# A change to a kernel

A Trainium2 kernel in Tile for eight cores. Each change is traced through the code before it is run; then its result is given, and at the end why.

## The reference

~~~python
import numpy as np
import jax
import jax.numpy as jnp
def _softmax(x, axis=-1):
    return jax.nn.softmax(x, axis=axis)
def _gelu(x):
    return jax.nn.gelu(x, approximate=True)
def _silu(x):
    return jax.nn.silu(x)
def _sigmoid(x):
    return jax.nn.sigmoid(x)
def _layernorm(x, axis=-1, eps=1e-05):
    m = jnp.mean(x, axis=axis, keepdims=True)
    v = jnp.var(x, axis=axis, keepdims=True)
    return (x - m) / jnp.sqrt(v + eps)
def _scatter_add(tgt, idx, src, axis=0):
    return tgt.at[idx].add(src)
def _segment_sum(src, seg, n):
    return jax.ops.segment_sum(src, seg, n)
kernel_name = 'mk_adj_ffn_d1_adj_r2_8df035'
def setup_float32(seed: int=0):
    np.random.seed(seed)
    _w = jnp.asarray
    def _rec_inputs():
        import jax
        import jax.numpy as jnp
        _gk = jax.random.key(0)
        x = 4.136e-05 + 0.9999 * jax.random.normal(jax.random.fold_in(_gk, 1), (4096, 256), jnp.float32)
        _a = jax.random.bernoulli(jax.random.fold_in(_gk, 2), 0.000488281, (4096, 4096))
        _a = jnp.logical_or(_a, jnp.swapaxes(_a, -1, -2))
        _a = jnp.logical_or(_a, jnp.eye(4096, dtype=bool))
        _af = _a.astype(jnp.float32)
        adj = _af
        return (x, adj)
    x, adj = _rec_inputs()
    def _L0_gnn_setup():
        import jax, jax.numpy as jnp
        import numpy as np
        N = 8192
        D_IN = 256
        D_OUT = 256
        AVG_DEG = 32.0
        key = jax.random.key(0)
        k1, k2, k3, k4 = jax.random.split(key, 4)
        p = AVG_DEG / N
        adjacency = (jax.random.uniform(k1, (N, N)) < p).astype(jnp.float32)
        adjacency = jnp.maximum(adjacency, adjacency.T)
        node_degree = jnp.sum(adjacency, axis=1, keepdims=True) + 1.0
        x = jax.random.normal(k2, (N, D_IN), dtype=jnp.float32)
        W = jax.random.normal(k3, (D_IN, D_OUT), dtype=jnp.float32) * (1.0 / np.sqrt(D_IN))
        b = jax.random.normal(k4, (D_OUT,), dtype=jnp.float32) * 0.01
        return {'x': x, 'adjacency': adjacency, 'node_degree': node_degree, 'W': W, 'b': b}
    _L0_gnn_all = _L0_gnn_setup()
    _L0_gnn_in = {k: v for k, v in _L0_gnn_all.items() if k in ('W', 'b')}
    del _L0_gnn_all
    def _L0_ffn_setup():
        import jax, jax.numpy as jnp
        import numpy as np
        IN_DIM = 256
        HID = 512
        E = 16
        TOPK = 2
        key = jax.random.key(0)
        ks = jax.random.split(key, 8)
        s = 0.02
        x = jax.random.normal(ks[0], (4, 1024, IN_DIM), dtype=jnp.float32)
        Wr = jax.random.normal(ks[1], (IN_DIM, E), dtype=jnp.float32) * s
        br = jnp.zeros((E,), dtype=jnp.float32)
        W1 = jax.random.normal(ks[2], (E, IN_DIM, HID), dtype=jnp.float32) * s
        b1 = jnp.zeros((E, HID), dtype=jnp.float32)
        W2 = jax.random.normal(ks[3], (E, HID, IN_DIM), dtype=jnp.float32) * s
        b2 = jnp.zeros((E, IN_DIM), dtype=jnp.float32)
        return {'x': x, 'Wr': Wr, 'br': br, 'W1': W1, 'b1': b1, 'W2': W2, 'b2': b2}
    _L0_ffn_all = _L0_ffn_setup()
    _L0_ffn_in = {k: v for k, v in _L0_ffn_all.items() if k in ('Wr', 'br', 'W1', 'b1', 'W2', 'b2')}
    del _L0_ffn_all
    return {'x': x, 'adj': adj, 'L0_gnn_W': _L0_gnn_in['W'], 'L0_gnn_b': _L0_gnn_in['b'], 'L0_ffn_Wr': _L0_ffn_in['Wr'], 'L0_ffn_br': _L0_ffn_in['br'], 'L0_ffn_W1': _L0_ffn_in['W1'], 'L0_ffn_b1': _L0_ffn_in['b1'], 'L0_ffn_W2': _L0_ffn_in['W2'], 'L0_ffn_b2': _L0_ffn_in['b2']}
def reference_float32(x, adj, L0_gnn_W, L0_gnn_b, L0_ffn_Wr, L0_ffn_br, L0_ffn_W1, L0_ffn_b1, L0_ffn_W2, L0_ffn_b2):
    import jax
    import jax.numpy as jnp
    def _L0_gnn_ref(x, adjacency, node_degree, W, b):
        import jax, jax.numpy as jnp
        import numpy as np
        N = 8192
        D_IN = 256
        D_OUT = 256
        AVG_DEG = 32.0
        n = adjacency.shape[0]
        a_hat = adjacency + jnp.eye(n, dtype=adjacency.dtype)
        dinv = jax.lax.rsqrt(node_degree)
        a_norm = dinv * a_hat * dinv
        pooled = a_norm @ x + x
        return jax.nn.relu(pooled @ W + b)
    def _L0_ffn_ref(x, Wr, br, W1, b1, W2, b2):
        import jax, jax.numpy as jnp
        import numpy as np
        IN_DIM = 256
        HID = 512
        E = 16
        TOPK = 2
        token_shape = x.shape[:-1]
        xf = x.reshape(-1, x.shape[-1])
        T = xf.shape[0]
        logits = xf @ Wr + br
        probs = jax.nn.softmax(logits, axis=-1)
        topk_w, topk_idx = jax.lax.top_k(probs, TOPK)
        topk_w = topk_w / jnp.maximum(topk_w.sum(-1, keepdims=True), 1e-09)
        combine = jnp.zeros((T, E), dtype=xf.dtype).at[jnp.arange(T)[:, None], topk_idx].add(topk_w)
        y = jnp.zeros_like(xf)
        for e in range(E):
            h = jax.nn.gelu(xf @ W1[e] + b1[e], approximate=False)
            o = h @ W2[e] + b2[e]
            y = y + combine[:, e:e + 1] * o
        y = xf + y
        return y.reshape(*token_shape, IN_DIM)
    deg = jnp.maximum((adj != 0).astype(jnp.float32).sum(-1), 1.0)
    x = x + _L0_gnn_ref(_layernorm(x, axis=-1), adj, deg[..., None], L0_gnn_W, L0_gnn_b)
    x = x + _L0_ffn_ref(_layernorm(x, axis=-1)[None], L0_ffn_Wr, L0_ffn_br, L0_ffn_W1, L0_ffn_b1, L0_ffn_W2, L0_ffn_b2)[0]
    return x
_drawn_inputs = setup_float32
def setup_float32(seed=0):
    import zlib
    import numpy as np
    out = dict(_drawn_inputs(seed))
    spreads = {'L0_ffn_br': (0.0, 0.287), 'L0_ffn_b1': (0.0, 0.8), 'L0_ffn_b2': (0.0, 0.272)}
    factors = {'L0_gnn_b': 8.0}
    for name, (base, spread) in spreads.items():
        noise = np.random.default_rng([zlib.crc32(name.encode()), seed]).standard_normal(out[name].shape)
        drawn = base * np.exp(spread * noise) if base else spread * noise
        out[name] = jnp.asarray(drawn.astype(out[name].dtype))
    for name, factor in factors.items():
        out[name] = (out[name] * factor).astype(out[name].dtype)
    return out
def setup_inputs():
    return {k: jnp.asarray(v).astype(jnp.bfloat16) for k, v in setup_float32(0).items()}
def reference(**inputs):
    out = reference_float32(**{k: v.astype(jnp.float32) for k, v in inputs.items()})
    return jax.tree.map(lambda v: v.astype(jnp.bfloat16), out)
~~~

## The kernel

This version passes the check below. Lines that stand in the diff are not repeated here, as marked.

~~~python
import concourse.bass as bass
import concourse.tile as tile
from concourse import mybir
from concourse.masks import make_identity
ALU = mybir.AluOpType
ACTF = mybir.ActivationFunctionType
BF = mybir.dt.bfloat16
FP16 = mybir.dt.float16
F32 = mybir.dt.float32
I32 = mybir.dt.int32
U32 = mybir.dt.uint32
U16 = mybir.dt.uint16
AX = mybir.AxisListType
PSUM = bass.MemoryType.PSUM
RG = [list(range(8))]
def input_shard_spec():
    s = ("core_a", "core_b", "hbm")
    return {"adj": (s, None)}
def kernel(tc, ins, outs):
    nc = tc.nc
    x, adj = ins["x"], ins["adj"]
    W, b = ins["L0_gnn_W"], ins["L0_gnn_b"]
    Wr, br = ins["L0_ffn_Wr"], ins["L0_ffn_br"]
    W1, b1, W2, b2 = ins["L0_ffn_W1"], ins["L0_ffn_b1"], ins["L0_ffn_W2"], ins["L0_ffn_b2"]
    out = outs[0]
    V, S, G, T = nc.vector, nc.scalar, nc.gpsimd, nc.tensor
    pid = nc.partition_id()
    SP = [mybir.EngineType.SP]
# ... lines 29 to 38 stand in the diff
        Wrsb = sb.tile([128, 2, 16], BF, name="Wrsb")
        bbc = sb.tile([128, 256], BF, name="bbc")
        brbc = sb.tile([128, 16], BF, name="brbc")
        b1sb = sb.tile([16, 512], BF, name="b1sb")
        b2sb = sb.tile([16, 256], BF, name="b2sb")
        nc.scalar.dma_start(out=Wsb[:], in_=W[:, :].rearrange("(r p) d -> p r d", p=128))
        nc.scalar.dma_start(out=Wrsb[:], in_=Wr[:, :].rearrange("(r p) e -> p r e", p=128))
        nc.scalar.dma_start(out=bbc[:], in_=b[:].partition_broadcast(128))
# ... lines 47 to 53 stand in the diff
        V.memset(ones[:], 1.0)
        zeros = sb.tile([128, 512], BF, name="zeros")
        V.memset(zeros[:], 0.0)
        epst = sb.tile([128, 1], F32, name="epst")
        V.memset(epst[:], 1e-5)
        tri = sb.tile([128, 128], BF, name="tri")
        G.affine_select(out=tri[:], in_=ones[:], compare_op=ALU.is_gt, fill=0.0, base=0,
                        pattern=[[1, 128]], channel_multiplier=-1)
        def iota(shape, dt, pattern, base=0, cm=0, nm=""):
            t = sb.tile(shape, dt, name=nm)
            G.iota(t[:], pattern=pattern, base=base, channel_multiplier=cm, allow_small_or_imprecise_dtypes=True)
            return t
        ie16 = iota([128, 16], F32, [[1, 16]], nm="ie16")
        it64 = iota([128, 64], FP16, [[1, 64]], base=1, nm="it64")
        itov = iota([128, NOV * 64], FP16, [[1, NOV * 64]], base=1, nm="itov")
        it512 = iota([128, 512], FP16, [[1, 512]], nm="it512")
        ipart = iota([128, 1], F32, [[0, 1]], cm=1, nm="ipart")
        thr = iota([128, 7], F32, [[64, 7]], base=64, nm="thr")
        kk = iota([128, 16], F32, [[1, 16]], nm="kk")
        vals = sb.tile([128, 4, 5], BF, name="vals")
        G.iota(vals[:, :, 0:1], pattern=[[0, 4], [0, 1]], base=0, channel_multiplier=1, allow_small_or_imprecise_dtypes=True)
        G.iota(vals[:, :, 1:2], pattern=[[128, 4], [0, 1]], base=0, channel_multiplier=0, allow_small_or_imprecise_dtypes=True)
# ... lines 76 to 82 stand in the diff
        zb = sb.tile([128, 4, 256], F32, name="zb")
        dinv = sb.tile([128, 4], F32, name="dinv")
        Ma = sb.tile([128, 4, 16], BF, name="Ma")
        oh1 = sb.tile([128, 4, 16], F32, name="oh1")
        lg = sb.tile([128, 4, 16], F32, name="lg")
        mx = sb.tile([128, 4, 8], F32, name="mx")
        mif = sb.tile([128, 4, 2], F32, name="mif")
        R1 = sb.tile([128, 4, 16], FP16, name="R1")
        Pst = sb.tile([128, 4, 1024], BF, name="Pst")
        b1T = sb.tile([128, 4, 16], F32, name="b1T")
        cbT = sb.tile([16, 4, 128], BF, name="cbT")
        def ln_coef(mv, n, nm):
            sd = wk.tile([128, n], F32, name="sd" + nm)
            rs = wk.tile([128, n], F32, name="rs" + nm, bufs=4)
            nmr = wk.tile([128, n], F32, name="nmr" + nm, bufs=4)
            S.activation(sd[:], mv[:, :, 1], ACTF.Sqrt, bias=epst[:], scale=1.0)
# ... lines 99 to 115 stand in the diff
                    st = wk.tile([128, 6], F32, name="st", bufs=4)
                    V.bn_stats(st[:], src[:, k, :])
                    V.bn_aggr(mv[:, k, :], st[:])
                rs, nmr = ln_coef(mv, n, "a")
                for k in range(n):
                    if engs[k] == "S":
                        S.activation(dst[:, k, :], src[:, k, :], ACTF.Identity, bias=nmr[:, k:k + 1], scale=rs[:, k:k + 1])
                    elif engs[k] == "G":
# ... lines 124 to 164 stand in the diff
                V.tensor_scalar(dg[:], degp[:, it:it + 1], 1.0, None, op0=ALU.max)
                V.reciprocal(dinv[:, it:it + 1], dg[:])
                z = wk.tile([128, 256], F32, name="z")
                V.scalar_tensor_tensor(z[:], zp[:], dinv[:, it:it + 1], zb[:, it, :], op0=ALU.mult, op1=ALU.add)
                x1 = wk.tile([128, 256], F32, name="x1")
                V.scalar_tensor_tensor(x1[:], z[:], 0.0, xo[:, it, :], op0=ALU.max, op1=ALU.add)
                st = wk.tile([128, 6], F32, name="st", bufs=4)
                V.bn_stats(st[:], x1[:])
                mv = wk.tile([128, 1, 2], F32, name="mvb")
                V.bn_aggr(mv[:, 0, :], st[:])
                rs, nm = ln_coef(mv, 1, "b")
# ... lines 176 to 187 stand in the diff
                V.max(mx[:, it, :], lg[:, it, :])
                mi = wk.tile([128, 8], U32, name="mi")
                V.max_index(mi[:], mx[:, it, :], lg[:, it, :])
# ... lines 191 to 214 stand in the diff
            V.tensor_tensor(cmp[:], cp[:].unsqueeze(2).to_broadcast([128, 16, 7]),
                            thr[:].unsqueeze(1).to_broadcast([128, 16, 7]), op=ALU.is_gt)
            nov = sb.tile([128, 16], F32, name="nov")
            V.reduce_sum(nov[:], cmp[:], axis=AX.X)
            inc_ = sb.tile([128, 16], F32, name="inc_")
            z16 = sb.tile([128, 16], F32, name="z16")
            V.memset(z16[:], 0.0)
            V.tensor_tensor_scan(inc_[:], nov[:], z16[:], 0.0, op0=ALU.add, op1=ALU.add)
            ekc = wk.tile([128, 16, 16], F32, name="ekc")
            V.tensor_tensor(ekc[:], inc_[:].unsqueeze(1).to_broadcast([128, 16, 16]),
                            kk[:].unsqueeze(2).to_broadcast([128, 16, 16]), op=ALU.is_le)
            ek = sb.tile([128, 16], F32, name="ek")
            V.reduce_sum(ek[:], ekc[:], axis=AX.X)
            V.tensor_scalar(ek[:], ek[:], 15.0, None, op0=ALU.min)
            eki = sb.tile([128, 16], I32, name="eki")
            V.tensor_copy(eki[:], ek[:])
            obm = sb.tile([128, 16], F32, name="obm")
            V.tensor_tensor(obm[:], inc_[:], nov[:], op=ALU.subtract)
            V.tensor_scalar(obm[:], obm[:], 64.0, -64.0, op0=ALU.mult, op1=ALU.add)
            av = sb.tile([128, 4, 16], F32, name="av")
            V.tensor_tensor(av[:], R1[:], obm[:].unsqueeze(1).to_broadcast([128, 4, 16]), op=ALU.add)
            V.scalar_tensor_tensor(av[:], R1[:], 64.0, av[:], op0=ALU.is_gt, op1=ALU.mult)
            a1 = sb.tile([128, 4, 16], F32, name="a1")
            V.tensor_tensor(a1[:], av[:], oh1[:], op=ALU.mult)
            q = sb.tile([128, 2, 4], F32, name="q")
            V.reduce_sum(q[:, 0, :], a1[:], axis=AX.X)
            qa = sb.tile([128, 4], F32, name="qa")
            V.reduce_sum(qa[:], av[:], axis=AX.X)
            V.tensor_tensor(q[:, 1, :], qa[:], q[:, 0, :], op=ALU.subtract)
            nlg = sb.tile([128, 4, 16], F32, name="nlg")
# ... lines 245 to 250 stand in the diff
            V.tensor_tensor(sel[:], ex[:], Ma[:], op=ALU.mult)
            sm = sb.tile([128, 4], F32, name="sm_")
            V.reduce_sum(sm[:], sel[:], axis=AX.X)
            den = sb.tile([128, 4], F32, name="den")
            V.scalar_tensor_tensor(den[:], Z[:], 1e-9, sm[:], op0=ALU.mult, op1=ALU.max)
            rd = sb.tile([128, 4], F32, name="rd")
            V.reciprocal(rd[:], den[:])
            cb = sb.tile([128, 4, 16], BF, name="cb")
            V.tensor_tensor(cb[:], sel[:], rd[:].unsqueeze(2).to_broadcast([128, 4, 16]), op=ALU.mult)
            w2 = sb.tile([128, 4], F32, name="w2")
            V.scalar_tensor_tensor(w2[:], sm[:], -1.0, rd[:], op0=ALU.add, op1=ALU.mult)
# ... lines 262 to 356 stand in the diff
                P1 = wk.tile([128, NOV * 64], BF, name="P1")
                V.tensor_scalar(P1[:], itov[:], q[:, 0, it:it + 1], None, op0=ALU.is_equal)
                P2 = wk.tile([128, NOV * 64], BF, name="P2")
                V.tensor_scalar(P2[:], itov[:], q[:, 1, it:it + 1], None, op0=ALU.is_equal)
# ... lines 361 to 367 stand in the diff
            eso = sb.tile([128, 8], F32, name="eso")
            e2 = ek[:].rearrange("p (g t) -> p g t", t=2)
            V.tensor_copy(eso[0:64, :], e2[0:64, :, 0])
# ... lines 371 to 385 stand in the diff
~~~

## The check

Each version is built for the chip and then run in the instruction-level simulator with its race detector on. The run must end, and the outputs must be finite and agree with the reference within bounds. A version can fail by a data race, a semaphore race, a deadlock, NaN or inf, wrong values, a read of memory that it has not written, or a refusal by the build. The simulator fills memory that was never written with NaN and refuses most reads of bytes that still belong to an earlier tile. Tile gives a tile its slot at its first write; tiles of one tag take their slots in the order in which the code first writes them, while other ready work may be reordered; a deadlock over slots is found when the kernel is built.

## Change 1, to the kernel above

~~~diff
--- before.py
+++ after.py
@@ -29,10 +29,7 @@
     NOV = 15
     with tc.sbuf_pool(name="sb", bufs=1) as sb, tc.tile_pool(name="wk", bufs=2) as wk:
         xo = sb.tile([128, 4, 256], BF, name="xo")
-        xr = sb.tile([128, 32, 256], BF, name="xr")
-        for c in range(8):
-            nc.sync.dma_start(out=xr[:, c * 4:(c + 1) * 4, :],
-                              in_=x[c * 512:(c + 1) * 512, :].rearrange("(t p) d -> p t d", p=128))
+        nc.scalar.dma_start(out=xo[:], in_=x[bass.ds(pid * 512, 512), :].rearrange("(t p) d -> p t d", p=128))
         W1sb = [sb.tile([128, 2, 512], BF, name=f"W1_{e}") for e in range(16)]
         W2sb = [sb.tile([128, 4, 256], BF, name=f"W2_{e}") for e in range(16)]
         Wsb = sb.tile([128, 2, 256], BF, name="Wsb")
@@ -47,7 +44,6 @@
         nc.scalar.dma_start(out=brbc[:], in_=br[:].partition_broadcast(128))
         nc.scalar.dma_start(out=b1sb[:], in_=b1[:, :])
         nc.scalar.dma_start(out=b2sb[:], in_=b2[:, :])
-        nc.scalar.dma_start(out=xo[:], in_=x[bass.ds(pid * 512, 512), :].rearrange("(t p) d -> p t d", p=128))
         ident = sb.tile([128, 128], BF, name="ident")
         make_identity(nc, ident[:])
         ones = sb.tile([128, 128], BF, name="ones")
@@ -76,7 +72,6 @@
         ess = sb.tile([128, 8], F32, name="ess")
         G.iota(ess[0:64, :], pattern=[[2, 8]], base=0, channel_multiplier=0, allow_small_or_imprecise_dtypes=True)
         G.iota(ess[64:128, :], pattern=[[2, 8]], base=1, channel_multiplier=0, allow_small_or_imprecise_dtypes=True)
-        xn = sb.tile([128, 32, 256], BF, name="xn")
         xno = sb.tile([128, 4, 256], BF, name="xno")
         h2a = sb.tile([128, 4, 256], BF, name="h2a")
         xb = sb.tile([128, 4, 256], F32, name="xb")
@@ -99,17 +94,38 @@
             V.reciprocal(rs[:], sd[:])
             V.scalar_tensor_tensor(nmr[:], mv[:, :, 0], -1.0, rs[:], op0=ALU.mult, op1=ALU.mult)
             return rs, nmr
-        with tc.tile_pool(name="fr", bufs=1) as fr, tc.tile_pool(name="pp", bufs=2, space=PSUM) as pp:
+        with tc.tile_pool(name="pp", bufs=1, space=PSUM) as pp:
+          with tc.tile_pool(name="fr", bufs=1) as fr:
+            xr = fr.tile([128, 32, 256], BF, name="xr")
+            xn = fr.tile([128, 32, 256], BF, name="xn")
             AT = [fr.tile([128, 32, 128], BF, name=f"AT{i}") for i in range(4)]
-            for it in range(4):
-                for c in range(2):
-                    nc.sync.dma_start_transpose(out=AT[it][:, c * 16:(c + 1) * 16, :],
-                                                in_=adj[it * 128:(it + 1) * 128, c * 2048:(c + 1) * 2048])
+            def ldx(c):
+                nc.sync.dma_start(out=xr[:, c * 4:(c + 1) * 4, :],
+                                  in_=x[c * 512:(c + 1) * 512, :].rearrange("(t p) d -> p t d", p=128))
+            def ldA(it, c):
+                nc.sync.dma_start_transpose(out=AT[it][:, c * 16:(c + 1) * 16, :],
+                                            in_=adj[it * 128:(it + 1) * 128, c * 2048:(c + 1) * 2048])
+            for c in range(4):
+                ldx(c)
+            ldA(0, 0)
+            ldx(4)
+            ldx(5)
+            ldA(1, 0)
+            ldx(6)
+            ldx(7)
+            ldA(2, 0)
+            ldA(3, 0)
+            for it in range(4):
+                ldA(it, 1)
             for e in range(16):
                 nc.sync.dma_start(out=W1sb[e][:], in_=W1[e, :, :].rearrange("(r p) h -> p r h", p=128))
                 nc.sync.dma_start(out=W2sb[e][:], in_=W2[e, :, :].rearrange("(r p) h -> p r h", p=128))
-            degp = pp.tile([128, 4], F32, name="degp", bufs=1)
+            degp = pp.tile([128, 4], F32, name="x")
             T.matmul(degp[:], zeros[:, 0:128], zeros[:, 0:4], start=True, stop=False, skip_group_check=True)
+            wu = pp.tile([128, 512], F32, name="tp")
+            for c in range(4):
+                for k in range(4):
+                    T.matmul(wu[:], zeros[:, 0:128], xr[:, c * 4:c * 4 + 2, :].rearrange("p t d -> p (t d)"), start=True, stop=True)
             def ln1(src, dst, n, engs):
                 mv = wk.tile([128, n, 2], F32, name="mv", bufs=3)
                 for k in range(n):
@@ -124,41 +140,43 @@
                         G.tensor_scalar(dst[:, k, :], src[:, k, :], rs[:, k:k + 1], nmr[:, k:k + 1], op0=ALU.mult, op1=ALU.add)
                     else:
                         V.tensor_scalar(dst[:, k, :], src[:, k, :], rs[:, k:k + 1], nmr[:, k:k + 1], op0=ALU.mult, op1=ALU.add)
+            ln1(xo, xno, 4, "VVSS")
             for c in range(8):
                 ln1(xr[:, c * 4:(c + 1) * 4, :], xn[:, c * 4:(c + 1) * 4, :], 4, "SGSG")
-            ln1(xo, xno, 4, "SGSG")
             def pre(it):
-                xoT = pp.tile([128, 2, 128], BF, name="sm")
+                xoT = pp.tile([128, 2, 128], BF, name="sm", bufs=2)
                 for d in range(2):
                     T.transpose(xoT[:, d, :], xno[:, it, d * 128:(d + 1) * 128], ident[:])
                 xoTs = wk.tile([128, 2, 128], BF, name="xoTs")
                 S.copy(xoTs[:], xoT[:])
-                zw = pp.tile([128, 256], F32, name="zp")
+                zw = pp.tile([128, 256], F32, name="zp", bufs=2)
                 for d in range(2):
                     T.matmul(zw[:], xoTs[:, d, :], Wsb[:, d, :], start=d == 0, stop=d == 1)
                 V.tensor_tensor(zb[:, it, :], zw[:], bbc[:], op=ALU.add)
-            def agg(it):
-                pl = pp.tile([128, 2, 128], F32, name="pl")
-                T.matmul(pl[:].rearrange("p a b -> p (a b)"), zeros[:, 0:128], zeros[:, 0:256], start=True, stop=False,
+            plt = [pp.tile([128, 2, 2, 128], F32, name="pl", bufs=2) for _ in range(2)]
+            for i in range(2):
+                T.matmul(plt[i][:].rearrange("p a b c -> p (a b c)"), zeros[:, 0:128], zeros[:], start=True, stop=False,
                          skip_group_check=True)
-                for c in range(2):
-                    nz = fr.tile([128, 16, 128], BF, name="nz", bufs=2)
-                    V.tensor_scalar(nz[:], AT[it][:, c * 16:(c + 1) * 16, :], 0.0, None, op0=ALU.not_equal)
-                    for k in range(16):
-                        jt = c * 16 + k
-                        for d in range(2):
-                            T.matmul(pl[:, d, :], xn[:, jt, d * 128:(d + 1) * 128], AT[it][:, jt, :], start=False,
-                                     stop=False, skip_group_check=True)
-                        T.matmul(degp[:, it:it + 1], nz[:, k, :], ones[:, 0:1], start=False, stop=False,
+            def agg(it, c):
+                pl = plt[it // 2][:, it % 2, :, :]
+                nz = fr.tile([128, 16, 128], BF, name="nz", bufs=2)
+                V.tensor_scalar(nz[:], AT[it][:, c * 16:(c + 1) * 16, :], 0.0, None, op0=ALU.not_equal)
+                for k in range(16):
+                    jt = c * 16 + k
+                    for d in range(2):
+                        T.matmul(pl[:, d, :], xn[:, jt, d * 128:(d + 1) * 128], AT[it][:, jt, :], start=False,
+                                 stop=c == 1 and k == 15, skip_group_check=True)
+                    T.matmul(degp[:, it:it + 1], nz[:, k, :], ones[:, 0:1], start=False, stop=c == 1 and k == 15,
+                             skip_group_check=True)
+                if c == 0:
+                    for d in range(2):
+                        T.matmul(pl[:, d, :], xno[:, it, d * 128:(d + 1) * 128], ident[:], start=False, stop=False,
                                  skip_group_check=True)
-                for d in range(2):
-                    T.matmul(pl[:, d, :], xno[:, it, d * 128:(d + 1) * 128], ident[:], start=False, stop=d == 1,
-                             skip_group_check=True)
                 return pl
             def post(it, pl):
                 plT = wk.tile([128, 2, 128], BF, name="plT")
                 S.copy(plT[:], pl[:])
-                zp = pp.tile([128, 256], F32, name="zp")
+                zp = pp.tile([128, 256], F32, name="zp", bufs=2)
                 for d in range(2):
                     T.matmul(zp[:], plT[:, d, :], Wsb[:, d, :], start=d == 0, stop=d == 1)
                 dg = wk.tile([128, 1], F32, name="dg")
@@ -176,12 +194,12 @@
                 h2 = h2a[:, it, :]
                 V.tensor_scalar(h2, x1[:], rs[:], nm[:], op0=ALU.mult, op1=ALU.add)
                 G.tensor_tensor(xb[:, it, :], x1[:], h2, op=ALU.add)
-                tp = pp.tile([128, 2, 128], BF, name="sm")
+                tp = pp.tile([128, 2, 128], BF, name="sm", bufs=2)
                 for r in range(2):
                     T.transpose(tp[:, r, :], h2[:, r * 128:(r + 1) * 128], ident[:])
                 h2T = wk.tile([128, 2, 128], BF, name="h2T")
                 S.copy(h2T[:], tp[:])
-                lp = pp.tile([128, 16], F32, name="sm")
+                lp = pp.tile([128, 16], F32, name="sm", bufs=2)
                 for r in range(2):
                     T.matmul(lp[:], h2T[:, r, :], Wrsb[:, r, :], start=r == 0, stop=r == 1)
                 V.tensor_tensor(lg[:, it, :], lp[:], brbc[:], op=ALU.add)
@@ -191,24 +209,109 @@
                 V.tensor_copy(mif[:, it, :], mi[:, 0:2])
                 V.tensor_scalar(oh1[:, it, :], ie16[:], mif[:, it, 0:1], None, op0=ALU.is_equal)
                 V.scalar_tensor_tensor(Ma[:, it, :], ie16[:], mif[:, it, 1:2], oh1[:, it, :], op0=ALU.is_equal, op1=ALU.add)
-                rk = pp.tile([128, 16], F32, name="sm")
+                rk = pp.tile([128, 16], F32, name="tp")
                 T.matmul(rk[:], tri[:], Ma[:, it, :], start=True, stop=it == 0)
                 for j in range(it):
                     T.matmul(rk[:], ones[:], Ma[:, j, :], start=False, stop=j == it - 1)
                 V.scalar_tensor_tensor(R1[:, it, :], rk[:], 1.0, Ma[:, it, :], op0=ALU.add, op1=ALU.mult)
-                V.tensor_tensor(Pst[:, it, :].rearrange("p (e s) -> p e s", e=16),
-                                it64[:].unsqueeze(1).to_broadcast([128, 16, 64]),
-                                R1[:, it, :].unsqueeze(2).to_broadcast([128, 16, 64]), op=ALU.is_equal)
-            pls = []
-            for it in range(4):
-                pl = agg(it)
-                pre(it)
-                post(it, pl)
-            bt = pp.tile([128, 4, 16], BF, name="sm")
+                ne = 4 if it == 3 else 16
+                for e in range(0, 16, ne):
+                    V.tensor_tensor(Pst[:, it, e * 64:(e + ne) * 64].rearrange("p (e s) -> p e s", e=ne),
+                                    it64[:].unsqueeze(1).to_broadcast([128, ne, 64]),
+                                    R1[:, it, e:e + ne].unsqueeze(2).to_broadcast([128, ne, 64]), op=ALU.is_equal)
+            bt = pp.tile([128, 4, 16], BF, name="tp")
             for m in range(4):
                 T.transpose(bt[:, m, :], b1sb[:, m * 128:(m + 1) * 128], ident[0:16, 0:16])
             S.copy(b1T[:], bt[:])
-            cp = pp.tile([128, 16], F32, name="sm")
+            for it in range(4):
+                pre(it)
+            for it in range(4):
+                agg(it, 0)
+            for it in range(4):
+                post(it, agg(it, 1))
+          with tc.tile_pool(name="stg", bufs=1, reuse_waits="tile") as sg:
+            every = sg.tile([128, 32, 256], BF, name="every")
+            Pov = sg.tile([128, 4, NOV * 64], BF, name="Pov")
+            Wk = [(sg.tile([128, 2, 512], BF, name=f"w1k{k}"), sg.tile([128, 4, 256], BF, name=f"w2k{k}")) for k in range(10)] \
+                + [(W1sb[k], W2sb[k]) for k in range(NOV - 10)]
+            tiles = [(W1sb[e], W2sb[e]) for e in range(16)] + Wk
+            acc = [pp.tile([128, 2, 256], F32, name="pl", bufs=2) for i in range(2)]
+            for i in range(2):
+                T.matmul(acc[i][:].rearrange("p a b -> p (a b)"), zeros[:, 0:128], zeros[:], start=True, stop=False,
+                         skip_group_check=True)
+            b1k = sb.tile([128, 4, 16], F32, name="b1k")
+            def meta(P, ng, ntile, es, nm):
+                tw = pp.tile([128, 8, 5], F32, name="tp")
+                for g in range(ng):
+                    n = min(128, ntile * 64 - g * 128)
+                    for it in range(4):
+                        T.matmul(tw[0:n, g, :], P[:, it, g * 128:g * 128 + n], vals[:, it, :], start=it == 0, stop=it == 3)
+                tws = sb.tile([128, 8, 5], F32, name="tws" + nm)
+                if ntile % 2:
+                    V.tensor_copy(tws[:, 0:ng - 1, :], tw[:, 0:ng - 1, :])
+                    V.tensor_copy(tws[0:64, ng - 1, :], tw[0:64, ng - 1, :])
+                    V.memset(tws[64:128, ng - 1, :], 0.0)
+                else:
+                    V.tensor_copy(tws[:], tw[:])
+                tok = sb.tile([128, 8], F32, name="tok" + nm)
+                V.tensor_tensor(tok[:], tws[:, :, 0], tws[:, :, 1], op=ALU.add)
+                w = sb.tile([128, 8], F32, name="w" + nm)
+                V.tensor_tensor(w[:], tws[:, :, 2], es[:], op=ALU.is_equal)
+                V.tensor_tensor(w[:], w[:], tws[:, :, 3], op=ALU.mult)
+                V.tensor_tensor(w[:], w[:], tws[:, :, 4], op=ALU.add)
+                return tok, w
+            def group(P, c0, t0, nt, bT):
+                n = nt * 64
+                outl = []
+                xgp = pp.tile([128, 2, 256], F32, name="x")
+                for r in range(2):
+                    for it in range(4):
+                        T.matmul(xgp[:, r, 0:n], h2a[:, it, r * 128:(r + 1) * 128], P[:, it, c0:c0 + n],
+                                 start=it == 0, stop=it == 3)
+                xg = wk.tile([128, 2, 256], BF, name="xg")
+                S.copy(xg[:, 0, 0:n], xgp[:, 0, 0:n])
+                V.tensor_copy(xg[:, 1, 0:n], xgp[:, 1, 0:n])
+                for pr in range((nt + 1) // 2):
+                    g = c0 // 128 + pr
+                    k = min(2, nt - pr * 2)
+                    hp = pp.tile([128, 4, 2, 64], F32, name="zp", bufs=2)
+                    for t in range(k):
+                        for m in range(4):
+                            for r in range(2):
+                                T.matmul(hp[:, m, t, :], tiles[t0 + pr * 2 + t][0][:, r, m * 128:(m + 1) * 128],
+                                         xg[:, r, pr * 128 + t * 64:pr * 128 + t * 64 + 64], start=r == 0, stop=r == 1)
+                    hb = wk.tile([128, 4, 2, 64], F32, name="hb")
+                    V.tensor_tensor(hb[:, :, 0:k, :], hp[:, :, 0:k, :],
+                                    bT[:, :, g * 2:g * 2 + k].unsqueeze(3).to_broadcast([128, 4, k, 64]), op=ALU.add)
+                    hs = wk.tile([128, 4, 2, 64], BF, name="hs")
+                    S.activation(hs[:, :, 0:k, :], hb[:, :, 0:k, :], ACTF.Gelu)
+                    yp = pp.tile([128, 2, 2, 64], F32, name="sm", bufs=2)
+                    for t in range(k):
+                        for r in range(2):
+                            for m in range(4):
+                                T.matmul(yp[:, r, t, :], tiles[t0 + pr * 2 + t][1][:, m, r * 128:(r + 1) * 128],
+                                         hs[:, m, t, :], start=m == 0, stop=m == 3)
+                    yT = wk.tile([128, 2, 128], BF, name="yT")
+                    if k == 1:
+                        V.memset(yT[:, :, 64:128], 0.0)
+                    S.copy(yT[:, :, 0:k * 64].rearrange("p r (t s) -> p r t s", s=64), yp[:, :, 0:k, :])
+                    tp = pp.tile([128, 2, 128], BF, name="tp")
+                    for r in range(2):
+                        T.transpose(tp[:, r, :], yT[:, r, :], ident[:])
+                    o = wk.tile([128, 256], BF, name="o", bufs=4)
+                    S.copy(o[:].rearrange("p (r d) -> p r d", r=2), tp[:])
+                    outl.append((g, o))
+                return outl
+            def comb(outl, tok, w, last):
+                for j, (g, o) in enumerate(outl):
+                    C = wk.tile([128, 512], BF, name="C", bufs=3)
+                    V.tensor_scalar(C[:], it512[:], tok[:, g:g + 1], w[:, g:g + 1], op0=ALU.is_equal, op1=ALU.mult)
+                    fin = last and j == len(outl) - 1
+                    for it in range(4):
+                        T.matmul(acc[it // 2][:, it % 2, :], C[:, it * 128:(it + 1) * 128], o[:], start=False,
+                                 stop=fin and it % 2 == 1, skip_group_check=True)
+            o0 = group(Pst, 0, 0, 4, b1T)
+            cp = pp.tile([128, 16], F32, name="tp")
             for j in range(4):
                 T.matmul(cp[:], ones[:], Ma[:, j, :], start=j == 0, stop=j == 3)
             cmp = wk.tile([128, 16, 7], F32, name="cmp")
@@ -245,6 +348,8 @@
             V.tensor_tensor(nlg[:], lg[:], mx[:, :, 0:1].to_broadcast([128, 4, 16]), op=ALU.subtract)
             ex = sb.tile([128, 4, 16], F32, name="ex")
             S.activation(ex[:], nlg[:], ACTF.Exp)
+            gl = sb.tile([128, 1], F32, name="gl")
+            S.activation(gl[:], ex[:, 0, 0:1], ACTF.Gelu)
             Z = sb.tile([128, 4], F32, name="Z")
             V.reduce_sum(Z[:], ex[:], axis=AX.X)
             sel = sb.tile([128, 4, 16], F32, name="sel")
@@ -262,95 +367,18 @@
             V.tensor_copy(vals[:, :, 4], w2[:])
             V.tensor_tensor(vals[:, :, 3], rd[:], w2[:], op=ALU.subtract)
             V.tensor_copy(vals[:, :, 2], mif[:, :, 0])
-            ct = pp.tile([16, 4, 128], BF, name="sm")
+            ct = pp.tile([16, 4, 128], BF, name="tp")
             for it in range(4):
                 T.transpose(ct[:, it, :], cb[:, it, :], ident[:])
             S.copy(cbT[:], ct[:])
-        ekr = [nc.values_load(eki[0:1, k:k + 1], engines=SP, min_val=0, max_val=15) for k in range(NOV)]
-        with tc.tile_pool(name="stg", bufs=6, reuse_waits="tile") as sg, \
-                tc.tile_pool(name="pe", bufs=2, space=PSUM, reuse_waits="tile") as pe:
-            Pov = sg.tile([128, 4, NOV * 64], BF, name="Pov", bufs=1)
-            Wk = []
             for k in range(NOV):
-                w1 = sg.tile([128, 2, 512], BF, name="w1k")
-                w2_ = sg.tile([128, 4, 256], BF, name="w2k")
-                nc.sync.dma_start(out=w1[:], in_=W1[bass.ds(ekr[k], 1), :, :].rearrange("a (r p) h -> p (a r) h", p=128))
-                nc.sync.dma_start(out=w2_[:], in_=W2[bass.ds(ekr[k], 1), :, :].rearrange("a (r p) h -> p (a r) h", p=128))
-                Wk.append((w1, w2_))
-            tiles = [(W1sb[e], W2sb[e]) for e in range(16)] + Wk
-            acc = [pe.tile([128, 2, 256], F32, name=f"acc{i}", bufs=1) for i in range(2)]
-            for i in range(2):
-                T.matmul(acc[i][:].rearrange("p a b -> p (a b)"), zeros[:, 0:128], zeros[:], start=True, stop=False,
-                         skip_group_check=True)
-            b1k = sb.tile([128, 4, 16], F32, name="b1k")
-            def meta(P, ng, ntile, es, nm):
-                tw = pe.tile([128, 8, 5], F32, name="tp", bufs=1)
-                for g in range(ng):
-                    n = min(128, ntile * 64 - g * 128)
-                    for it in range(4):
-                        T.matmul(tw[0:n, g, :], P[:, it, g * 128:g * 128 + n], vals[:, it, :], start=it == 0, stop=it == 3)
-                tws = sb.tile([128, 8, 5], F32, name="tws" + nm)
-                if ntile % 2:
-                    V.tensor_copy(tws[:, 0:ng - 1, :], tw[:, 0:ng - 1, :])
-                    V.tensor_copy(tws[0:64, ng - 1, :], tw[0:64, ng - 1, :])
-                    V.memset(tws[64:128, ng - 1, :], 0.0)
-                else:
-                    V.tensor_copy(tws[:], tw[:])
-                tok = sb.tile([128, 8], F32, name="tok" + nm)
-                V.tensor_tensor(tok[:], tws[:, :, 0], tws[:, :, 1], op=ALU.add)
-                w = sb.tile([128, 8], F32, name="w" + nm)
-                V.tensor_tensor(w[:], tws[:, :, 2], es[:], op=ALU.is_equal)
-                V.tensor_tensor(w[:], w[:], tws[:, :, 3], op=ALU.mult)
-                V.tensor_tensor(w[:], w[:], tws[:, :, 4], op=ALU.add)
-                return tok, w
-            def group(P, c0, t0, nt, tok, w, bT, last):
-                n = nt * 64
-                xgp = pe.tile([128, 2, 256], F32, name="xgp", bufs=1)
-                for r in range(2):
-                    for it in range(4):
-                        T.matmul(xgp[:, r, 0:n], h2a[:, it, r * 128:(r + 1) * 128], P[:, it, c0:c0 + n],
-                                 start=it == 0, stop=it == 3)
-                xg = wk.tile([128, 2, 256], BF, name="xg")
-                S.copy(xg[:, 0, 0:n], xgp[:, 0, 0:n])
-                V.tensor_copy(xg[:, 1, 0:n], xgp[:, 1, 0:n])
-                for pr in range((nt + 1) // 2):
-                    g = c0 // 128 + pr
-                    k = min(2, nt - pr * 2)
-                    hp = pe.tile([128, 4, 2, 64], F32, name="hp")
-                    for t in range(k):
-                        for m in range(4):
-                            for r in range(2):
-                                T.matmul(hp[:, m, t, :], tiles[t0 + pr * 2 + t][0][:, r, m * 128:(m + 1) * 128],
-                                         xg[:, r, pr * 128 + t * 64:pr * 128 + t * 64 + 64], start=r == 0, stop=r == 1)
-                    hb = wk.tile([128, 4, 2, 64], F32, name="hb")
-                    V.tensor_tensor(hb[:, :, 0:k, :], hp[:, :, 0:k, :],
-                                    bT[:, :, g * 2:g * 2 + k].unsqueeze(3).to_broadcast([128, 4, k, 64]), op=ALU.add)
-                    hs = wk.tile([128, 4, 2, 64], BF, name="hs")
-                    S.activation(hs[:, :, 0:k, :], hb[:, :, 0:k, :], ACTF.Gelu)
-                    yp = pe.tile([128, 2, 2, 64], F32, name="yp")
-                    for t in range(k):
-                        for r in range(2):
-                            for m in range(4):
-                                T.matmul(yp[:, r, t, :], tiles[t0 + pr * 2 + t][1][:, m, r * 128:(r + 1) * 128],
-                                         hs[:, m, t, :], start=m == 0, stop=m == 3)
-                    yT = wk.tile([128, 2, 128], BF, name="yT")
-                    if k == 1:
-                        V.memset(yT[:, :, 64:128], 0.0)
-                    S.copy(yT[:, :, 0:k * 64].rearrange("p r (t s) -> p r t s", s=64), yp[:, :, 0:k, :])
-                    tp = pe.tile([128, 2, 128], BF, name="tp", bufs=1)
-                    for r in range(2):
-                        T.transpose(tp[:, r, :], yT[:, r, :], ident[:])
-                    o = wk.tile([128, 256], BF, name="o")
-                    S.copy(o[:].rearrange("p (r d) -> p r d", r=2), tp[:])
-                    C = wk.tile([128, 512], BF, name="C", bufs=3)
-                    V.tensor_scalar(C[:], it512[:], tok[:, g:g + 1], w[:, g:g + 1], op0=ALU.is_equal, op1=ALU.mult)
-                    fin = last and pr == (nt + 1) // 2 - 1
-                    for it in range(4):
-                        T.matmul(acc[it // 2][:, it % 2, :], C[:, it * 128:(it + 1) * 128], o[:], start=False,
-                                 stop=fin and it % 2 == 1, skip_group_check=True)
+                ekr = nc.values_load(eki[0:1, k:k + 1], engines=SP, min_val=0, max_val=15)
+                nc.sync.dma_start(out=Wk[k][0][:], in_=W1[bass.ds(ekr, 1), :, :].rearrange("a (r p) h -> p (a r) h", p=128))
+                nc.sync.dma_start(out=Wk[k][1][:], in_=W2[bass.ds(ekr, 1), :, :].rearrange("a (r p) h -> p (a r) h", p=128))
             tok_s, w_s = meta(Pst, 8, 16, ess, "s")
-            for g in range(4):
-                group(Pst, g * 256, g * 4, 4, tok_s, w_s, b1T, False)
+            comb(o0, tok_s, w_s, False)
+            for g in range(1, 4):
+                comb(group(Pst, g * 256, g * 4, 4, b1T), tok_s, w_s, False)
             for it in range(4):
                 T.matmul(acc[it // 2][:, it % 2, :], cbT[:, it, :], b2sb[:], start=False, stop=False, skip_group_check=True)
             for it in range(4):
@@ -361,7 +389,7 @@
                 V.tensor_tensor(Pov[:, it, :], P1[:], P2[:], op=ALU.add)
             E = sb.tile([16, 16], BF, name="E")
             V.tensor_scalar(E[:], ek[0:16, :], ipart[0:16, :], None, op0=ALU.is_equal)
-            bk = pe.tile([128, 4, 16], F32, name="tp", bufs=1)
+            bk = pp.tile([128, 4, 16], F32, name="tp")
             for m in range(4):
                 T.matmul(bk[:, m, :], b1sb[:, m * 128:(m + 1) * 128], E[:], start=True, stop=True)
             V.tensor_copy(b1k[:], bk[:])
@@ -371,15 +399,14 @@
             V.tensor_copy(eso[64:128, :], e2[64:128, :, 1])
             tok_o, w_o = meta(Pov, 8, NOV, eso, "o")
             for g in range(4):
-                group(Pov, g * 256, 16 + g * 4, min(4, NOV - g * 4), tok_o, w_o, b1k, g == 3)
+                comb(group(Pov, g * 256, 16 + g * 4, min(4, NOV - g * 4), b1k), tok_o, w_o, g == 3)
             res = sb.tile([128, 4, 256], BF, name="res")
             for it in range(4):
                 V.tensor_tensor(res[:, it, :], acc[it // 2][:, it % 2, :], xb[:, it, :], op=ALU.add)
-        every = xr
-        with tc.collective(replica_groups=RG, shared_outs=[every[:]], sems=1) as cc:
-            (recv,) = cc.sems
-            inc = cc.remote_dma_broadcast_einops(every[:].rearrange("p (r t) f -> p r (t f)", r=8),
-                                                 res[:].rearrange("p t f -> p (t f)"), remote_sem=recv,
-                                                 repeat="R p f -> S p R f")
-            cc.wait_inc(recv, inc, acquire=[every[:]])
-        nc.sync.dma_start(out=out[:, :].rearrange("(q p) d -> p q d", p=128), in_=every[:])
+            with tc.collective(replica_groups=RG, shared_outs=[every[:]], sems=1) as cc:
+                (recv,) = cc.sems
+                inc = cc.remote_dma_broadcast_einops(every[:].rearrange("p (r t) f -> p r (t f)", r=8),
+                                                     res[:].rearrange("p t f -> p (t f)"), remote_sem=recv,
+                                                     repeat="R p f -> S p R f")
+                cc.wait_inc(recv, inc, acquire=[every[:]])
+            nc.sync.dma_start(out=out[:, :].rearrange("(q p) d -> p q d", p=128), in_=every[:])
~~~

### Trace

1. The hunks in order:
   - H1, H2: `xr` leaves `sb`; the `xo` load moves to the front of the scalar queue.
   - H3: `xn` leaves `sb`.
   - H4: pool `pp` goes to bufs=1 and stays open to the end. `fr` takes `xr`, `xn`, `AT`. Loads go through `ldx`/`ldA`; `degp` takes tag "x"; `wu` (tag "tp") runs warm-up matmuls.
   - H5: `ln1(xo…)` comes first. `plt` is two one-bank tiles (tag "pl"), each holding two row tiles. `agg(it, c)` is split in halves.
   - H6, H7: tags "sm", "zp", "tp" are renamed or resized; `Pst` for it=3 is built in four parts; `bt` moves up. `stg` holds `every`, `Pov` and ten weight pairs; five further pairs alias `W1sb`/`W2sb`. `group` returns its outputs and `comb` scatters them; `o0 = group(Pst, 0, 0, 4, b1T)` runs before routing ends.
   - H8: a dummy Gelu into `gl`.
   - H9: the expert gathers move into one loop, then `meta` and the `comb`/`group` loop.
   - H10, H11: `bk` takes tag "tp"; the collective uses the new `every`.

2. PSUM. Tags are "x" 1, "tp" 1, "sm" 2, "zp" 2, "pl" 2, which is eight banks. Largest tiles: `xgp` 2·256·4 = 2048 B, `wu` 512·4 = 2048, `hp` 4·2·64·4 = 2048, `plt` 2·2·128·4 = 2048, `acc` 2048. Each fits one 2 KiB bank, so the space is exactly full and legal.

3. SBUF peak is while `fr` is open. `fr`: 16384 + 16384 + 4·8192 + 2·4096 = 73728 B.
   `sb`: weights, `xo` and constants through `ess` 75936; `xno`, `h2a`, `xb`, `zb` 12288, giving 88224; routing state through `R1` 960, giving 89184; `Pst` 8192, `b1T` 256, `cbT` 1024, giving 98656; late small tiles 2816 and `res` 2048, giving about 103520.
   `wk`: statistics tiles 928, `xoTs`/`plT` 2048, `z`/`x1` 4096, `dg`/`h2T`/`mi` 1152, `cmp`/`ekc` 2944, `P1`/`P2` 7680, `xg`/`hb`/`hs`/`yT` 9216, `o` 2048, `C` 3072, giving 33184.
   The sum is 210432 B. The Trainium skill's SBUF page gives about 208 KiB usable, 212992 B, so about 2.5 KiB remains. `stg` needs 16384 + 7680 + 10·4096 = 65024 B, less than the `fr` it follows.

4. Do the one-slot tags form a cycle? "tp" order is `wu`, `bt`, `rk` 0..3, two transposes of group 0, `cp`, `ct`, `tw`, and so on. `wu` has no reader and ends with its last matmul; `bt` is read by `S.copy(b1T[:], bt[:])`; `rk` by the `R1` line. No reader needs a later "tp" tile. "x" passes from `degp`, last read in `post(3)`, to `xgp`. "pl" passes from `plt[0]`, last copied in `post(1)`, to `acc[0]`. Tag `o` has four slots; `o0` holds two until `comb(o0, …)`, and no other `o` is written before that. No cycle.

5. Are the accumulations sound with two row tiles in one bank? The opening matmul over `zeros[:]` has start=True, covers all 512 columns and sets their bits. Everything after is start=False and adds. For it=0: 16 tiles at c=0, the identity term, 16 at c=1, then `S.copy(plT[:], pl[:])`. agg(1,1) writes columns 256..511 of that bank while `post(0)` reads the rest. Tile orders same-bank accesses of two engines, so no collision occurs. `degp` is zeroed over its four columns likewise.

6. New operands. `wu` multiplies BF zeros by `xr[:, c*4:c*4+2, :]`, 512 contiguous columns already loaded by `ldx(0..3)`. The split `Pst` build has ne=4, e=0,4,8,12, columns 0..1023, complete. `gl` reads `ex` after its Exp. `group` no longer needs `tok`/`w`; `vals` columns 2..4 are written before `meta`. All legal and written.

7. `every` reuses `fr` memory and is filled remotely. Could a peer write while `xr` is still read here? It is declared in `shared_outs=[every[:]]`, and Tile exempts the collective's ready signals because peers wait for them. The tile's slot waits for earlier owners. The wait `cc.wait_inc(recv, inc, acquire=[every[:]])` precedes the output DMA. No fault is visible.

8. The aliased weights. `+ [(W1sb[k], W2sb[k]) for k in range(NOV - 10)]` with NOV = 15 gives k = 0,1,2,3,4. So Wk[10]=W1sb[0], Wk[11]=W1sb[1], Wk[12]=W1sb[2], Wk[13]=W1sb[3], Wk[14]=W1sb[4]. Which base experts have been consumed when the gathers overwrite them?

9. Code order: `o0 = group(Pst, 0, 0, 4, b1T)` reads `tiles[0..3]`. Then `for k in range(NOV):` writes `Wk[k][0]` and `Wk[k][1]`. First trip k=0 writes a `stg` pair; k=10 overwrites W1sb[0], after group 0; k=13 overwrites W1sb[3], also after group 0. The last, k=14, overwrites W1sb[4] and W2sb[4].
   Only afterwards comes `for g in range(1, 4): comb(group(Pst, g * 256, g * 4, 4, b1T), …)`. At g=1, t0=4, pr=0, t=0, the matmul takes `tiles[4][0]`, which is `W1sb[4]`.

10. Can the order save it? Tile keeps the code order of a write followed by a read of the same tile, so group 1 waits for the gather and reads the new bytes. There is no race, only the wrong expert. The new bytes are expert ek[14], from `reduce_sum` of inc_ <= 14 capped at 15. ek[14] would have to equal 4 to be harmless. That needs overflow tile 14 to belong to expert 4. There are 1024 assignments over sixteen experts of 64 slots; overflow tiles are few, and when the total is below 15, ek[14] becomes 15.

11. Size of the error. Every first-64 assignment of expert 4 on each core uses foreign W1 and W2 but expert 4's b1. With W scaled by 0.02 and b1 spread 0.8, an expert output is about 0.2 to 0.25 per element, so the difference is about 0.3, times a combine weight near 0.5. That is about 0.15 typical and larger at the tails, on roughly a tenth of the rows, against outputs of order 2. It is finite and far above bf16 rounding. The bounds themselves are not printed.

12. The remaining aliases are sound: overflow tiles 10..14 are read as `tiles[26..30]` in the last two groups, after the gathers.

13. Forecast: slots, banks, space and the collective close. The certain fault on every schedule is `W1sb[4]`/`W2sb[4]` being overwritten at k=14 before group 1 reads them for expert 4. The run should end with finite but wrong rows. The residual doubt is a very loose bound.

Verdict before the run: it gives wrong values (chance of passing: 9 in 100).

### Result

The version gave wrong values.

~~~text
AssertionError: relative error 2.477195e-02 > 2e-2
assert 0.02477195099937317 < 0.02
~~~

## Trying a fix

Steps 8 to 10 found it: the fifth alias pair, W1sb[4]/W2sb[4], is overwritten at k=14 before group g=1 reads it. The check measured 2.477195e-02 against its 2e-2 bound. Group 0 frees only four pairs, so an eleventh pair in stg is needed.

~~~diff
--- before.py
+++ after.py
@@ -233,6 +233,6 @@
             every = sg.tile([128, 32, 256], BF, name="every")
             Pov = sg.tile([128, 4, NOV * 64], BF, name="Pov")
-            Wk = [(sg.tile([128, 2, 512], BF, name=f"w1k{k}"), sg.tile([128, 4, 256], BF, name=f"w2k{k}")) for k in range(10)] \
-                + [(W1sb[k], W2sb[k]) for k in range(NOV - 10)]
+            Wk = [(sg.tile([128, 2, 512], BF, name=f"w1k{k}"), sg.tile([128, 4, 256], BF, name=f"w2k{k}")) for k in range(11)] \
+                + [(W1sb[k], W2sb[k]) for k in range(NOV - 11)]
             tiles = [(W1sb[e], W2sb[e]) for e in range(16)] + Wk
             acc = [pp.tile([128, 2, 256], F32, name="pl", bufs=2) for i in range(2)]
~~~

Gathers 11 to 14 now overwrite only the weights of experts 0 to 3, which group 0 has already read, and expert 4 keeps its own. The added pair takes 4096 B, so stg grows from 65024 to 69120 B, still below the 73728 B of fr; PSUM is unchanged. The run reached the comparison, so a hidden race is unlikely. What remains is some other numerical error inside the 2.477195e-02. Chance of passing: 93 in 100.

The patched version passed the check.

The run confirms that the aliasing was what pushed the error past the bound; it does not show how much error remains, and the patched version was not run on a chip. The patch cures the fault and adds no order beyond what the buffers need. It gives up one of the five aliased pairs and 4096 B per partition in `stg`. The printed code shows no other alias to mend.

## Why change 1 failed

The deciding rule comes from the code: a tile's old contents must be read, in code order, before the tile is refilled. Tile keeps a write and a later read of one tile in that order, so it preserves a wrong program faithfully. Before the change all fifteen pairs were `stg` tiles, and no base weight was overwritten. A chip would compute the same wrong rows, since the dataflow itself is wrong; not run.

The trace in hindsight. Steps 8 to 10 decided it.

Step 3 holds: its `stg` sum "16384 + 7680 + 10·4096 = 65024 B" recounts correctly, and the build accepted the space in both versions.

Step 13's doubt about a loose bound is settled, though the bound was exceeded by only about 0.0048.

Step 7's conclusion on the collective met no objection in the passing run, but one of its reasons is off. The exemption of a collective's ready signals concerns a helper's instructions queued behind a chosen one, which this code does not do. That `cc.wait_inc` precedes the output DMA in the code is true, but by default it holds no engine; the output DMA waits for the count because it reads `every`, which `acquire=[every[:]]` names.

To carry over. When a refill reuses tiles that still hold other operands, check for each reused tile that the last read of its old contents comes before the refill in code order: here five pairs were reused and only four experts consumed.
